# A change to a kernel

A Trainium2 kernel in raw Bass. Each change is traced through the code before it is run; then its result is given, and at the end why.

## The inputs

From the reference program:

~~~python
kernel_name = 'mk_gnn_ffn_d2_gnn_r32_c02d28'
~~~

The reference program's inputs, by name, type and shape:

~~~text
x: float32 [3125, 256]
src: int32 [50000]
dst: int32 [50000]
edge_attr_64: float32 [50000, 64]
L0_gnn_w1: float32 [256, 128]
L0_gnn_b1: float32 [128]
L0_gnn_w2: float32 [128, 256]
L0_gnn_b2: float32 [256]
L0_gnn_gcn_w: float32 [256, 1]
L0_gnn_gcn_b: float32 [1]
L0_ffn_W_gat: float32 [256, 16]
L0_ffn_att_src: float32 [4, 4]
L0_ffn_att_dst: float32 [4, 4]
L0_ffn_b_gat: float32 [16]
L0_ffn_ln_gamma: float32 [16]
L0_ffn_ln_beta: float32 [16]
L0_ffn_W1: float32 [4, 256, 512]
L0_ffn_b1: float32 [4, 512]
L0_ffn_W2: float32 [4, 512, 256]
L0_ffn_b2: float32 [4, 256]
L0_ffn_edge_index: int32 [2, 32768]
L1_gnn_W: float32 [256, 256]
L1_gnn_A: float32 [1, 576]
L1_ffn_gamma: float32 [256]
L1_ffn_beta: float32 [256]
L1_ffn_Wr: float32 [256, 8]
L1_ffn_br: float32 [8]
L1_ffn_W1: float32 [8, 256, 512]
L1_ffn_b1: float32 [8, 512]
L1_ffn_W2: float32 [8, 512, 256]
L1_ffn_b2: float32 [8, 256]
~~~

## The kernel

This version passes the check below. Parts that the changes do not touch are left out, as marked.

~~~python
from contextlib import ExitStack
import concourse.bass as bass
from concourse import mybir
F32 = mybir.dt.float32
BF16 = mybir.dt.bfloat16
I32 = mybir.dt.int32
ALU = mybir.AluOpType
ACT = mybir.ActivationFunctionType
AX_X = mybir.AxisListType.X
N = 3125
P = 125
J = N // P
D = 256
# ... lines 14 to 29 left out
G2 = 8
B2 = T2 // G2
S2 = 4
NE1 = 8
FE = 64
ZF = D + 3
UW = 6
SW = 10
QW = 128
# ... lines 39 to 53 left out
BANK = 512 // 3
SPLITS = (0, 6, 12, 18, 24, 26)
SPLIT_OF = [sum(i >= n for n in SPLITS[1:]) for i in range(BI)]
LP = -(-TW // 4)
# ... lines 58 to 64 stand in the diff
PARTS = (slice(0, SPLIT), slice(SPLIT, P))
ROUND = 12582912.0
EPS = 1e-5
BN = 6
NODE_GROUPS = tuple((j, min(j + 4, J)) for j in range(0, J, 4))
class Link:
    def __init__(self, eng, sem):
        self.eng, self.sem, self.n = eng, sem, 0
# ... lines 73 to 83 left out
class Memory:
# ... lines 85 to 93 left out
    def ps(self, name, shape, dt=F32):
        return self.ctx.enter_context(self.nc.psum_tensor(self.prefix + name, shape, dt))
    def sem(self, name):
        self.sems.append(self.nc.alloc_semaphore(self.prefix + name))
        return self.sems[-1]
def layernorm_stats(v, link, x, st, small, std, var_ready, n_var, std_ready):
# ... lines 100 to 106 left out
    link(v.tensor_tensor(b, st[:, :, 1], st[:, :, 4], ALU.subtract))
# ... lines 108 to 110 left out
    v.tensor_scalar(a, c, 1.0 / D, EPS, ALU.mult, ALU.add).then_inc(var_ready, 1)
    v.wait_ge(std_ready, n_var)
    link(v.reciprocal(rstd, std))
class NodeNorm:
    def __init__(self, m, scale=1.0, bias=EPS):
        self.scale, self.bias = scale, bias
        self.st = m.sb("norm_st", [P, J, BN])
        self.mv = m.sb("norm_mv", [P, J, 2])
        self.var = m.sb("norm_var", [P, J])
# ... lines 120 to 127 stand in the diff
            v.bn_stats(self.st[:, j, :], x[:, j, :]).then_inc(link.sem, 1)
        link.loop_end(j1 - j0)
        v.wait_ge(link.sem, link.n)
        for j in range(j0, j1):
# ... lines 132 to 134 left out
        v.tensor_scalar(self.var[:, j0:j1], self.mv[:, j0:j1, 1], self.scale, self.bias, ALU.mult, ALU.add).then_inc(self.var_ready, 1)
    def root(self, act, g):
        j0, j1 = NODE_GROUPS[g]
        act.wait_ge(self.var_ready, g + 1)
        act.activation(self.std[:, j0:j1], self.var[:, j0:j1], ACT.Sqrt).then_inc(self.std_ready, 1)
    def turn_over(self, v, link, g):
        j0, j1 = NODE_GROUPS[g]
        v.wait_ge(self.std_ready, g + 1)
        link(v.reciprocal(self.rstd[:, j0:j1], self.std[:, j0:j1]))
        v.scalar_tensor_tensor(self.shift[:, j0:j1], self.mv[:, j0:j1, 0], -1.0, self.rstd[:, j0:j1],
                               ALU.mult, ALU.mult).then_inc(self.rstd_ready, 1)
    def apply(self, act, xl, x, g):
        j0, j1 = NODE_GROUPS[g]
        act.wait_ge(self.rstd_ready, g + 1)
# ... lines 149 to 164 stand in the diff
        for j in range(j0, j1):
            ins = pe.transpose(ps[k][:, (j - j0) * P:(j - j0 + 1) * P], c.xl[:, j, k * 128:(k + 1) * 128], c.ident[0:P, 0:P])
        ins.then_inc(turned, 1)
def keep_warm(pe, c, ps, count):
    for _ in range(count):
        pe.matmul(ps[:], c.zeros_b[:], c.zeros_b[:].unsqueeze(1).broadcast_to([128, 4, 128]), start=True, stop=True)
def copy_group(act, c, ps, ps_free, turned, g, scaled=None):
    j0, j1 = NODE_GROUPS[g]
    for k in range(K):
        act.wait_ge(turned, g * K + k + 1)
        to, of = c.xt[:, k, j0 * P:j1 * P], ps[k][:, 0:(j1 - j0) * P]
# ... lines 176 to 179 left out
        ins.then_inc(ps_free, 1)
def three_parts(v, link, parts, rest, value):
    link(v.tensor_copy(parts[0], value))
    link(v.tensor_tensor(rest, value, parts[0], ALU.subtract))
    link(v.tensor_copy(parts[1], rest))
    link(v.tensor_tensor(rest, rest, parts[1], ALU.subtract))
    link(v.tensor_copy(parts[2], rest))
def constants(nc, c, io):
    with ExitStack() as ctx:
# ... lines 189 to 194 left out
        with nc.Block() as block:
            @block.sync
            def _(sp):
                whole, last, rest = LAST
                sp.dma_start(c.dst_pad[0:E1], io["dst"]).then_inc(c.padded, 16)
                sp.dma_start(c.src_pad[0:E1], io["src"]).then_inc(c.padded, 16)
                tiles = io["dst"][0:last * 4 * QW].rearrange("(p k q) -> p k q", k=4, q=QW)
                sp.dma_start(c.last_rows[0:whole], tiles[0:whole]).then_inc(c.last_in, 16)
                sp.wait_ge(filled, 1)
                sp.dma_start(c.last_rows[whole:last], tiles[whole:last]).then_inc(c.last_in, 16)
                sp.dma_start(c.last_rows[last:LP].rearrange("p k q -> p (k q)")[:, 0:rest],
                             io["dst"][last * 4 * QW:E1].unsqueeze(0)).then_inc(c.last_in, 16)
                for part in PARTS:
# ... lines 208 to 226 left out
class EdgeIds:
    def __init__(self, m):
# ... lines 229 to 231 left out
        self.ids_in, self.rows_ready, self.hi_ready, self.hi_out, self.turned = (
            m.sem("ids_" + n) for n in ("in", "rows_ready", "hi_ready", "hi_out", "turned"))
# ... lines 234 to 244 left out
    def tensor(self, pe, c, banks):
        pe.wait_ge(self.rows_ready, 1)
        for rows, bank in zip((self.rows_f[:, 0, :, :], self.rows_hi, self.rows_lo), banks):
            for b in range(C2):
                ins = pe.transpose(bank[:, b * R2:(b + 1) * R2], rows[:, b, :], c.ident[:])
        ins.then_inc(self.turned, 1)
# ... lines 251 to 257 left out
    def keep(self, v, banks):
        v.wait_ge(self.turned, 1)
        for to, bank in zip((self.src_i, self.dst_hi, self.dst_lo), banks):
            v.tensor_copy(to[:], bank[:, 0:T2])
def block_gcn(nc, c, io, keep, of_weights):
    with ExitStack() as ctx:
# ... lines 264 to 317 left out
        ps_gate = local.ps("ps_gate", [128, 512])
        ps_h, ps_turn, ps_warm = looked[0:2], looked[2:4], ps_gate
        w_in, turned, turn_free = m.sem("w_in"), m.sem("turned"), m.sem("turn_free")
# ... lines 321 to 330 left out
        var_ready, std_ready, shift_ready = m.sem("var_ready"), m.sem("std_ready"), m.sem("shift_ready")
# ... lines 332 to 339 left out
        spa_in, spa_ready, xl_ready = m.sem("spa_in"), m.sem("spa_ready"), m.sem("xl_ready")
# ... lines 341 to 343 left out
        with ExitStack() as edges:
# ... lines 345 to 352 left out
            with ExitStack() as early:
                f = Memory(nc, early, "gcn_")
# ... lines 355 to 369 left out
        c.xl = Memory(nc, keep).sb("xl_nodes", [P, J, D])
        ids = c.ids = EdgeIds(m)
        c.wts = ExpertWeights(nc, of_weights, "L0_ffn", NE0)
        ids.scratch(local)
        norm = NodeNorm(local)
        xl = local.sb("xl", [P, J, D])
# ... lines 376 to 381 stand in the diff
                sp.dma_start(gcn_w[:], io["L0_gnn_gcn_w"].rearrange("d o -> o d").broadcast_to([P, D])).then_inc(gcn_in, 16)
                sp.dma_start(gcn_b[:], io["L0_gnn_gcn_b"].unsqueeze(0).broadcast_to([P, 1])).then_inc(gcn_in, 16)
                sp.dma_start(w1[:], io["L0_gnn_w1"].rearrange("(k p) r -> p k r", p=128)).then_inc(gate_in, 16)
                sp.dma_start(w2[:], io["L0_gnn_w2"]).then_inc(gate_in, 16)
# ... lines 386 to 434 left out
            def _(act):
                act.wait_ge(var_ready, 1)
                act.activation(std[:, 0, :], small[:, 2, :], ACT.Sqrt).then_inc(std_ready, 1)
# ... lines 438 to 447 left out
                act.wait_ge(var_ready, 2)
                act.activation(std[:, 1, :], deg[:], ACT.Sqrt).then_inc(std_ready, 1)
# ... lines 450 to 453 left out
                def normed(j0, j1):
                    for j in range(j0, min(j1, J)):
                        act.activation(xl[:, j, :], c.x[:, j, :], ACT.Identity, bias=shift[:, j:j + 1],
                                       scale=small[:, 1, j:j + 1]).then_inc(xl_ready, 1)
                normed(0, AHEAD)
                act.wait_ge(spa_in, 1)
                act.activation(spa[:], hd_rest[:], ACT.Sigmoid).then_inc(spa_ready, 1)
                for g in range(groups + 2):
# ... lines 462 to 468 stand in the diff
            @block.tensor
            def _(pe):
                pe.wait_ge(whole_ready, 1)
                pe.matmul(looked[2][:, 0:J], c.ones[0:LP, :], whole[:], start=True, stop=True).then_inc(whole_summed, 1)
# ... lines 473 to 541 left out
                keep_warm(pe, c, ps_warm, 12)
                def product(g):
                    pe.wait_ge(turn_free, (g + 1) * K)
                    for j in range(*NODE_GROUPS[g]):
                        to = ps_h[j // HALF][:, (j % HALF) * HW:(j % HALF + 1) * HW]
                        for k in range(K):
# ... lines 548 to 554 stand in the diff
                product(groups - 1)
            @block.vector
            def _(v):
                link = Link(v, chain)
# ... lines 559 to 578 left out
                link(v.tensor_tensor(item_t[:], item_n[:], item_w[:], ALU.subtract))
# ... lines 580 to 587 left out
                layernorm_stats(v, link, c.x, st, small, std[:, 0, :], var_ready, 1, std_ready)
# ... lines 589 to 591 left out
                v.tensor_tensor(dst_rows[:], dst_rows[:], spread(w_base[:], 2, [128, I4, QW]), ALU.subtract).then_inc(dst_ready, 1)
# ... lines 593 to 627 left out
                def compare(i):
                    v.wait_ge(line_in[i % 3], 16 * (i // 3 + 1))
                    if i >= 2:
                        v.wait_ge(looked_up, i - 1)
                    v.tensor_scalar(hi_hot_t[:, i % 2, :], hi_lines[i % 3][0:P, :], c.col[0:P, 0:1], None,
                                    ALU.is_equal).then_inc(hot_t_ready, 1)
                to_nodes(1)
                v.tensor_scalar(deg[:], node_sum[:], 1.0, None, ALU.add).then_inc(var_ready, 1)
                v.wait_ge(gcn_in, 32)
                for j in range(J):
                    if j >= 2:
                        v.wait_ge(chain, link.n + j - 1)
                    v.scalar_tensor_tensor(prod[:, j % 2, :], c.x[:, j, :], small[:, 0, j:j + 1], gcn_w[:],
                                           ALU.subtract, ALU.mult, accum_out=h[:, j:j + 1]).then_inc(chain, 1)
# ... lines 642 to 650 left out
                v.wait_ge(std_ready, 2)
# ... lines 652 to 660 left out
                def find(i):
                    v.wait_ge(looked_up, i + 1)
                    v.tensor_tensor(found[:], looked[i % 4][:, 0:GI * J].rearrange("q (g j) -> q g j", j=J),
                                    lo_hot[:, span(i), 0:J], ALU.mult).then_inc(looked_free, 1)
                    v.wait_ge(looked_free, i + 1)
                    link(v.tensor_reduce(val[:, span(i)], found[:], AX_X, ALU.add))
                def split(n):
                    now = slice(SPLITS[n] * GI, SPLITS[n + 1] * GI)
                    link(v.tensor_copy(val_b[:, now, 0], val[:, now]))
                    link(v.tensor_tensor(val_rest[:, now], val[:, now], val_b[:, now, 0], ALU.subtract))
                    link(v.tensor_copy(val_b[:, now, 1], val_rest[:, now]))
                    link(v.tensor_tensor(val_rest[:, now], val_rest[:, now], val_b[:, now, 1], ALU.subtract))
                    v.tensor_copy(val_b[:, now, 2], val_rest[:, now]).then_inc(val_ready, 1)
                for i in range(BI):
                    if i + 1 < BI and i:
                        compare(i + 1)
                    find(i)
# ... lines 678 to 694 left out
                ids.keep(v, parts)
                v.wait_ge(spa_ready, 1)
                def update(g):
                    j0, j1 = NODE_GROUPS[g]
                    v.wait_ge(xl_ready, j1)
                    for j in range(j0, j1):
                        ins = v.scalar_tensor_tensor(grown[:, g % 2, j - j0, :], gate1[:], spa[:, j:j + 1], xl[:, j, :], ALU.add, ALU.mult)
# ... lines 702 to 704 left out
                    j0, j1 = half * HALF, min((half + 1) * HALF, J)
                    of = ps_h[half][0:P, 0:(j1 - j0) * HW].rearrange("p (j r) -> p j r", r=HW)
                    v.tensor_copy(c.h[:, j0:j1, :], of[:, :, 0:HF])
                    return v.tensor_copy(c.a_dst[:, j0:j1, :], of[:, :, HF:HW])
# ... lines 709 to 717 stand in the diff
                link(keep_h(1))
                v.sem_inc(h_table_ready, 1)
                link(v.tensor_reduce(c.most_of[0:P, :], c.h[:, :, HX:HF].rearrange("p j h -> p h j"), AX_X, ALU.max))
                v.sem_inc(most_in, 1)
def top2_gates(v, link, c, s, m2, exp_ready, exp_done):
# ... lines 723 to 726 left out
    def pick(i, score, t):
        link(v.tensor_reduce(t, score, AX_X, ALU.max))
        if i:
            v.tensor_tensor(m2.gap[:], t, top[:, 0, :], ALU.subtract).then_inc(exp_ready, 1)
# ... lines 731 to 754 left out
def block_gat_edges(nc, c, io):
    with ExitStack() as ctx:
        m = Memory(nc, ctx, "gat_edges_")
        src_i, dst_hi, dst_lo = c.ids.src_i, c.ids.dst_hi, c.ids.dst_lo
        lo_hot = m.sb("lo_hot", [Q2, S2, G2, J], BF16)
        hi_line = m.sb("hi_line", [P, 2, G2 * Q2], BF16)
        hi_hot_t = m.sb("hi_hot_t", [P, 2, G2 * Q2], BF16)
        hi_hot = m.sb("hi_hot", [Q2, 2, G2, P])
        payload = m.sb("payload", [Q2, 2, G2, J * HF])
        ring = m.sb("ring", [Q2, S2, G2, HF])
        a_dst_e = m.sb("a_dst_e", [Q2, 2, G2, HEADS])
        logit = m.sb("logit", [Q2, 2, 2, G2, HEADS])
        below = m.sb("below", [Q2, 2, G2, HEADS])
        found = m.sb("found", [Q2, 2, G2, HEADS, J])
# ... lines 769 to 779 left out
        turned = [m.ps(f"turned{i}", [Q2, T2]) for i in range(2)]
# ... lines 781 to 791 left out
        gathered = [m.sem(f"ge_gathered{i}") for i in range(S2)]
        some = lambda i, n: bass.ds(i, n) if not isinstance(i, int) else slice(i, i + n)
        with nc.Block() as block:
            @block.sync
            def _(sp):
                lines = c.hi_line_dram2.rearrange("(b e) -> b e", e=G2 * Q2)
                for s in range(2):
                    sp.dma_start(hi_line[:, s, :], lines[s:s + 1, :].broadcast_to([P, G2 * Q2])).then_inc(line_in[s], 16)
                for i, name in enumerate(("L0_ffn_b_gat", "L0_ffn_ln_gamma", "L0_ffn_ln_beta")):
                    sp.dma_start(params[:, i, :], io[name].unsqueeze(0).broadcast_to([P, HX])).then_inc(s_["par_in"], 16)
                def load(b, s):
                    sp.wait_ge(s_["hot_t_ready"], b * 2 + (s - 1))
                    sp.dma_start(hi_line[:, s, :], lines[bass.ds(b * 2 + s, 1), :].broadcast_to([P, G2 * Q2])).then_inc(line_in[s], 16)
# ... lines 805 to 813 left out
            def _(pool):
                for i in range(B2):
                    slot = i % S2
                    if i >= S2:
                        pool.wait_ge(s_["ring_free"], i - S2 + 1)
                    for u in range(G2):
                        at = bass.IndirectOffsetOnAxis(ap=src_i[:, i * G2 + u:i * G2 + u + 1], axis=0)
                        pool.indirect_dma_start(ring[:, slot, u, :], None, c.h_table, at).then_inc(gathered[slot], 16)
            @block.scalar
            def _(act):
# ... lines 824 to 829 left out
                act.wait_ge(s_["var_ready"], 1)
                act.activation(stat[:, 2, :], stat[:, 1, :], ACT.Sqrt).then_inc(s_["std_ready"], 1)
# ... lines 832 to 834 left out
            def _(pe):
# ... lines 836 to 844 left out
                def add_up(i, s, g0=0, g1=G2, seen=0):
                    pe.wait_ge(s_["payload_ready"], i + (1 + seen))
# ... lines 847 to 860 left out
                add_up(B2 - 1, 1, G2 // 2, G2, 1).then_inc(s_["all_summed"], 1)
            @block.vector
            def _(v):
# ... lines 864 to 868 left out
                def self_edges():
# ... lines 870 to 874 left out
                    v.tensor_tensor(own[:, 1, :, :], own[:, 0, :, :], own[:, 1, :, :], ALU.subtract).then_inc(s_["self_in"], 1)
# ... lines 876 to 882 left out
                def compare(s, seen):
                    v.wait_ge(line_in[s], seen)
                    v.tensor_scalar(hi_hot_t[:, s, :], hi_line[:, s, :], c.col[0:P, 0:1], None,
                                    ALU.is_equal).then_inc(s_["hot_t_ready"], 1)
                def low(i, slot):
                    v.tensor_tensor(lo_hot[:, slot, :, :], spread(dst_lo[:, some(i * G2, G2)], 2, [Q2, G2, J]),
                                    spread(lo_row, 1, [Q2, G2, J]), ALU.is_equal).then_inc(s_["lo_ready"], 1)
                def find(i, s, slot):
                    v.wait_ge(s_["lo_ready"], i + 1)
                    v.wait_ge(s_["looked_up"], i + 1)
                    for half in range(2):
                        ins = v.tensor_tensor(found[:, s, half * 4:half * 4 + 4, :, :],
                                              looked[s][:, half, 0:4 * J * HEADS].rearrange("q (g h j) -> q g h j", g=4, j=J),
                                              spread(lo_hot[:, slot, half * 4:half * 4 + 4, :], 2, [Q2, 4, HEADS, J]), ALU.mult)
                    ins.then_inc(s_["looked_free"], 1)
                    v.wait_ge(s_["looked_free"], i + 3)
                    v.tensor_reduce(a_dst_e[:, s, :, :], found[:, s, :, :, :], AX_X, ALU.add).then_inc(s_["found_done"], 1)
                def logits(i, s, slot, seen):
                    v.wait_ge(s_["found_done"], i + 1)
                    v.tensor_tensor(logit[:, s, 1, :, :], a_dst_e[:, s, :, :], spread(c.most[:], 1, [Q2, G2, HEADS]), ALU.add)
                    v.wait_ge(gathered[slot], seen)
                    v.tensor_tensor(logit[:, s, 0, :, :], ring[:, slot, :, HX:HF], a_dst_e[:, s, :, :], ALU.add).then_inc(s_["logit_chain"], 1)
                    v.wait_ge(s_["logit_chain"], i * 2 + 1)
                    v.scalar_tensor_tensor(logit[:, s, :, :, :], logit[:, s, :, :, :], 0.2, logit[:, s, :, :, :], ALU.mult, ALU.max).then_inc(s_["logit_chain"], 1)
                    v.wait_ge(s_["logit_chain"], i * 2 + 2)
                    v.tensor_tensor(below[:, s, :, :], logit[:, s, 0, :, :], logit[:, s, 1, :, :], ALU.subtract).then_inc(s_["exp_ready"], 1)
                def high(i, s):
                    v.wait_ge(s_["payload_free"], i + 1)
                    v.tensor_tensor(hi_hot[:, s, :, :], spread(dst_hi[:, some(i * G2, G2)], 2, [Q2, G2, P]),
                                    spread(hi_row, 1, [Q2, G2, P]), ALU.is_equal)
                def scale_rows(i, s, slot):
                    v.wait_ge(s_["exp_done"], i + 1)
                    v.tensor_tensor(rows[s][:, :, 0:HX].rearrange("q t (h e) -> q t h e", e=NE0), ring[:, slot, :, 0:HX].rearrange("q t (h e) -> q t h e", e=NE0),
                                    spread(rows[s][:, :, HX:HF], 3, [Q2, G2, HEADS, NE0]), ALU.mult).then_inc(s_["ring_free"], 1)
                def lay_out(i, s, slot, g0=0, g1=G2):
                    v.wait_ge(s_["ring_free"], i + 1)
                    v.tensor_tensor(payload[:, s, g0:g1, :].rearrange("q g (j f) -> q g j f", f=HF),
                                    spread(lo_hot[:, slot, g0:g1, :], 3, [Q2, g1 - g0, J, HF]),
                                    spread(rows[s][:, g0:g1, :], 2, [Q2, g1 - g0, J, HF]), ALU.mult).then_inc(s_["payload_ready"], 1)
                def payloads(i, s, slot):
                    scale_rows(i, s, slot)
# ... lines 924 to 947 stand in the diff
                lay_out(last, s, slot, 0, G2 // 2)
                lay_out(last, s, slot, G2 // 2, G2)
                v.wait_ge(s_["all_summed"], 1)
                summed = ps_sum[:, 0:J * HF].rearrange("p (j f) -> p j f", f=HF)
# ... lines 952 to 959 left out
                v.tensor_scalar(var, var, 1.0 / HX, EPS, ALU.mult, ALU.add).then_inc(s_["var_ready"], 1)
                link(v.tensor_tensor(a16, a16, spread(params[:, 1, :], 1, [P, J, HX]), ALU.mult))
                link(v.tensor_reduce(score[:], a16.rearrange("p j (h e) -> p j e h", e=NE0), AX_X, ALU.add))
                v.wait_ge(s_["std_ready"], 1)
# ... lines 964 to 967 left out
def route(v, link, c, experts, scratch, count_ready, counted, ps_cnt):
    e = experts
    count, triangle, before, size, start, run, used, slot, reset = scratch
# ... lines 971 to 977 left out
    link(v.tensor_tensor(run[:], run[:], chosen, ALU.subtract))
# ... lines 979 to 982 left out
    link(v.tensor_tensor(start[:], start[:], size[:], ALU.subtract))
    link(v.scalar_tensor_tensor(before[:], start[0:P, :], 128.0, ps_cnt[0:P, 0:e], ALU.mult, ALU.add))
    link(v.tensor_tensor(run[:], run[:], spread(before[:], 2, [P, e, J]), ALU.add))
    for i in range(2):
        link(v.tensor_tensor(used[:], run[:], c.pick[:, i, 0:e, :], ALU.mult))
        link(v.tensor_reduce(slot[:, i, :], used.rearrange("p e j -> p j e"), AX_X, ALU.add))
def expert_of_tile(v, link, c, experts, tiles, start, later, passed, expert_of, known):
    e = experts
    link(v.tensor_tensor(later[:], spread(start[0:1, 1:e], 1, [1, tiles, e - 1]),
                         spread(c.row[0:1, 0:tiles], 2, [1, tiles, e - 1]), ALU.is_le))
# ... lines 993 to 995 left out
def invert(v, link, c, tiles, slot, scratch, hots_ready, turned_back, ps_inv, rows_ready, meanwhile):
# ... lines 997 to 999 left out
    link(v.tensor_scalar(slot_t[:], flat(slot[:]), -63.5, 1.0 / 128, ALU.add, ALU.mult))
# ... lines 1001 to 1033 left out
class ExpertWeights:
# ... lines 1035 to 1053 left out
    def store_rows(self, sp, c):
        nodes = c.x_rows[1:N + 1, :].rearrange("(p j) d -> p j d", j=J)
        for part in PARTS:
            sp.dma_start(nodes[part], c.xl[part]).then_inc(self.x_out, 16)
        self.stored = 16 * len(PARTS)
def back_rows(c, i, g):
    j0, j1 = NODE_GROUPS[g]
    row = i * ROWS_I + 1 + g * 4 * P
    return c.y_rows[row:row + 4 * P, :].rearrange("(p j) d -> p j d", j=4)[:, 0:j1 - j0, :]
def add_backs(v, link, c, g, done, backs):
    j0, j1 = NODE_GROUPS[g]
# ... lines 1065 to 1072 left out
class ToOutput:
# ... lines 1074 to 1079 left out
        pass
    def begin_scalar(self, act):
        pass
    def begin_vector(self, v, link):
# ... lines 1084 to 1090 stand in the diff
    def sync(self, sp, gathered, x_ready):
        c, out = self.c, self.io["out"].rearrange("(w d) f -> d w f", d=P)
        for g, (j0, j1) in enumerate(NODE_GROUPS):
            for i, to in enumerate((c.xl, self.y_back)):
                for part in PARTS:
                    sp.dma_start(to[part, j0:j1, :], back_rows(c, i, g)[part]).then_inc(gathered[g], 16)
        for g, (j0, j1) in enumerate(NODE_GROUPS):
            sp.wait_ge(x_ready, g + 1)
            for part in PARTS:
                sp.dma_start(out[part, j0:j1, :], c.x[part, j0:j1, :]).then_inc(self.stored, 16)
        sp.wait_ge(self.stored, 16 * len(NODE_GROUPS) * len(PARTS))
    def vector(self, v, link, gathered, x_ready):
        c = self.c
        for g in range(len(NODE_GROUPS)):
            v.wait_ge(gathered[g], 16 * 2 * len(PARTS))
            add_backs(v, link, c, g, x_ready, (lambda j: c.xl[:, j, :], lambda j: self.y_back[:, j, :]))
class ToZ:
    def __init__(self, nc, c, io, m, banks):
        self.c, self.io, self.m = c, io, m
        self.turn, self.z_banks, (self.ps_w, self.ps_cols, self.ps_wa, self.warm, self.ps_a) = banks
        self.norm = NodeNorm(m)
        self.w = m.sb("z_w", [128, K, D])
        self.wt = m.sb("z_wt", [128, K, ZF - 1])
# ... lines 1114 to 1116 left out
        (self.w_in, self.a_turned, self.a_ready, self.w_turned, self.w_ready, self.wa_summed, self.wt_ready, self.turned, self.turn_free,
         self.z_summed, self.z_copied, self.kept, self.ones_set, self.ad_ready, self.ad_out) = (m.sem("z_" + n) for n in (
            "w_in", "a_turned", "a_ready", "w_turned", "w_ready", "wa_summed", "wt_ready", "turned", "turn_free",
            "z_summed", "z_copied", "kept", "ones_set", "ad_ready", "ad_out"))
        self.z_out = [m.sem(f"z_out{i}") for i in range(ZS)]
        c.tables.scratch(m, self.ps_a)
    def late(self, m):
        self.y_back = m.sb("y_back", [P, YS, 4, D])
        self.xt = m.sb("z_xt", [128, K, 2, 4 * P])
        self.z = m.sb("z", [P, ZS, 4, ZF])
# ... lines 1127 to 1142 left out
    def gpsimd(self, pool):
        self.c.tables.gpsimd(pool, self.c)
    def sync(self, sp, gathered, x_ready):
        c = self.c
        groups = len(NODE_GROUPS)
        def load(g):
            j0, j1 = NODE_GROUPS[g]
            if g >= YS:
                sp.wait_ge(x_ready, g - YS + 1)
            for i, to in enumerate((c.xl[:, j0:j1, :], self.y_back[:, g % YS, 0:j1 - j0, :])):
                for part in PARTS:
                    sp.dma_start(to[part], back_rows(c, i, g)[part]).then_inc(gathered[g], 16)
        def store(g):
            j0, j1 = NODE_GROUPS[g]
            sp.wait_ge(self.z_copied, j1)
            for part in PARTS:
                sp.dma_start(c.z_table.rearrange("(p j) f -> p j f", j=J)[part, j0:j1, :],
# ... lines 1160 to 1184 stand in the diff
                if j >= len(self.z_banks):
                    pe.wait_ge(self.z_copied, j - len(self.z_banks) + 1)
                for k in range(K):
# ... lines 1188 to 1202 stand in the diff
                act.wait_ge(self.z_summed, NODE_GROUPS[g - 2][1])
            for k in range(K):
                act.wait_ge(self.turned, g * K + k + 1)
                act.copy(self.xt[:, k, g % 2, 0:(j1 - j0) * P], self.turn[k][:, 0:(j1 - j0) * P]).then_inc(self.turn_free, 1)
        def keep(g):
            if g >= ZS:
                act.wait_ge(self.z_out[g % ZS], 16 * len(PARTS) * (g // ZS))
                act.wait_ge(self.kept, g - ZS + 1)
            for j in range(*NODE_GROUPS[g]):
                act.wait_ge(self.z_summed, j + 1)
                act.copy(self.z[:, g % ZS, j % 4, 1:ZF], self.z_banks[j % len(self.z_banks)][0:P, 0:ZF - 1]).then_inc(self.z_copied, 1)
        act.wait_ge(self.ones_set, 1)
# ... lines 1215 to 1225 stand in the diff
        v.wait_ge(self.a_turned, 1)
        v.tensor_copy(self.a_cols.rearrange("p s k -> p (s k)"), self.ps_cols[:, 0:2 * K]).then_inc(self.a_ready, 1)
    def vector(self, v, link, gathered, x_ready):
        c, norm, groups = self.c, self.norm, len(NODE_GROUPS)
        link(v.memset(c.most_of[:], -3e38))
# ... lines 1231 to 1237 stand in the diff
            v.tensor_copy(self.scores[:, :, j0:j1], self.z[:, g % ZS, 0:j1 - j0, D + 1:D + 3].rearrange("p j s -> p s j")).then_inc(self.kept, 1)
        for g in range(groups):
# ... lines 1240 to 1252 stand in the diff
def block_experts(nc, c, io, pre, experts, edge_table, wts, tail_of):
    hc = 4
    tiles = (2 * N + experts * 127) // 128
    up_w = K * hc * 128
    groups = len(NODE_GROUPS)
    assert tiles % XS == 0 and tiles % YB == 0
    with ExitStack() as ctx:
# ... lines 1260 to 1262 left out
        before = m.sb("before", [P, experts])
# ... lines 1264 to 1268 left out
        slot = m.sb("slot", [P, 2, J])
# ... lines 1270 to 1272 left out
        inv = m.sb("inv", [128, 2, tiles])
        second = m.sb("second", [128, 4, tiles])
        from_i = m.sb("from_i", [128, tiles], I32)
        to_i = m.sb("to_i", [128, tiles], I32)
        later = m.sb("later", [1, tiles, experts - 1])
        passed = m.sb("passed", [1, tiles])
        expert_of = m.sb("expert_of", [1, tiles], I32)
# ... lines 1280 to 1285 left out
        ps_x = [m.ps(f"ps_x{s}", [128, 512]) for s in range(2)]
        ps_h = [m.ps(f"ps_h{s}", [128, 512]) for s in range(2)]
        ps_y = [m.ps(f"ps_y{s}", [128, 512]) for s in range(2)]
        ps_cnt = m.ps("ps_cnt", [128, 512])
        ps_inv = m.ps("ps_inv", [128, 512])
        if edge_table is not None:
            chunks = tiles - 2
# ... lines 1293 to 1303 left out
        xs_turned, xs_t_ready, w1_ready, up_done, hidden_ready, down_done, y_ready = (
            m.sem(n) for n in ("xs_turned", "xs_t_ready", "w1_ready", "up_done", "hidden_ready", "down_done", "y_ready"))
        y_out = [m.sem(f"y_out{i}") for i in range(YB)]
        chain, x_ready, known = m.sem("chain"), m.sem("x_ready"), m.sem("known")
        gathered = [m.sem(f"gathered{i}") for i in range(groups)]
        tail = tail_of(nc, c, io, m, (ps_x, ps_h + ps_y, (*ps_y, ps_cnt, ps_h[1], ps_inv)))
        one = lambda t: bass.ds(t, 1) if not isinstance(t, int) else slice(t, t + 1)
# ... lines 1311 to 1319 left out
        with nc.Block() as block:
            @block.sync
            def _(sp):
# ... lines 1323 to 1338 left out
                for s in range(YB):
                    sp.wait_ge(y_out[s], 16 * (tiles // YB))
                tail.sync(sp, gathered, x_ready)
            @block.gpsimd
            def _(pool):
# ... lines 1344 to 1351 left out
                for t in range(tiles):
                    if t + XS < tiles:
                        pool.wait_ge(xs_turned, t + 1)
                        fetch(t + XS)
                    pool.wait_ge(y_ready, t + 3)
# ... lines 1357 to 1360 left out
                tail.gpsimd(pool)
            @block.tensor
            def _(pe):
# ... lines 1364 to 1366 left out
                for k in range(2 * J):
                    if k % J == 0:
                        pe.wait_ge(hots_ready, k // J + 1)
                    ins = pe.matmul(ps_inv[:, 0:2 * tiles], hot_r[:, k, :, :], hot_v[:, k, :, :], start=(k == 0), stop=(k == 2 * J - 1))
# ... lines 1371 to 1373 left out
                tail.begin_tensor(pe)
                def turn(t, s, seen):
                    pe.wait_ge(xs_in[s], seen)
# ... lines 1377 to 1388 left out
                def down(t, s):
                    e = pe.value_load(expert_of[0:1, one(t)], min_val=0, max_val=experts - 1)
                    pe.wait_ge(hidden_ready, t + 1)
                    pe.wait_ge(y_ready, t + 1)
# ... lines 1393 to 1396 left out
                turn(0, 0, 16)
# ... lines 1398 to 1400 left out
                turn(1, 1, 16)
                up(1, 1)
                def step(t, s, seen):
                    turn(t + 2, (s + 2) % XS, seen)
                    down(t, s % 2)
                    up(t + 2, s % 2)
                with pe.Fori(0, tiles // XS - 1) as b:
                    for s in range(XS):
                        step(b * XS + s, s, b * 16 + 16 * ((s + 2) // XS + 1))
                for s in range(2):
# ... lines 1411 to 1417 stand in the diff
                with act.Fori(0, tiles // 2) as b:
                    for s in range(2):
                        t = b * 2 + s
                        act.wait_ge(up_done, t + 1)
# ... lines 1422 to 1426 left out
                tail.scalar(act)
            @block.vector
            def _(v):
                link = Link(v, chain)
                v.sem_inc(y_ready, 2)
                v.sem_inc(down_done, 2)
                route(v, link, c, experts, (count, triangle, before, size, start, run, used, slot, reset), count_ready, counted, ps_cnt)
                def meanwhile():
                    expert_of_tile(v, link, c, experts, tiles, start, later, passed, expert_of, known)
                invert(v, link, c, tiles, slot, (slot_t, slot_r, pair, slot_t2, slot_r2, pair_2, hot_r, hot_t, hot_v, inv, second, from_i, to_i),
# ... lines 1437 to 1439 left out
                tail.begin_vector(v, link)
# ... lines 1441 to 1445 left out
                def turned(t, s):
# ... lines 1447 to 1454 left out
                def finish(t, s, stored):
                    e = v.value_load(expert_of[0:1, one(t)], min_val=0, max_val=experts - 1)
                    v.wait_ge(down_done, t + 3)
                    if not isinstance(stored, int) or stored:
                        v.wait_ge(y_out[s], stored)
                    v.tensor_tensor(y[:, s, :], ps_y[s % 2][:, 0:D], b2[:, bass.ds(e, 1), :].squeeze(1), ALU.add).then_inc(y_ready, 1)
                v.wait_ge(wts.w_in, wts.loaded)
                v.wait_ge(b1_ready, 1)
                for s in range(2):
                    weights(s, s)
                    turned(s, s)
                def step(t, s, stored, seen):
                    v.wait_ge(hidden_ready, t + 1)
                    weights(t + 2, s % 2)
                    turned(t + 2, s % 2)
                    finish(t, s, stored)
                    if edge_table is not None:
                        v.wait_ge(attr_in[s % 2], seen)
                        v.tensor_tensor(attr[:, s % 2, :, :], attr[:, s % 2, :, :], spread(attr_w[:], 1, [R1, qe, FE]),
                                        ALU.mult).then_inc(attr_mul, 1)
                        v.wait_ge(attr_mul, t + 1)
                        v.tensor_reduce(attr_out.rearrange("r (b q) -> r b q", q=qe)[:, one(t), :].squeeze(1),
                                        attr[:, s % 2, :, :], AX_X, ALU.add).then_inc(attr_done, 1)
# ... lines 1478 to 1482 left out
                last = tiles // YB - 1
# ... lines 1484 to 1504 left out
    def tensor(self, pe, c):
        pe.wait_ge(self.rows_in, 16 * I4)
        for k in range(I4):
            ins = pe.transpose(self.ps_a[:, k * 128:(k + 1) * 128], self.edge_rows[:, k, :], c.ident[:])
        ins.then_inc(self.rows_turned, 1)
    def vector(self, v, link, c):
        v.wait_ge(self.rows_in, 16 * I4)
        link(v.tensor_reduce(c.most_of[:, 1:2], self.edge_rows.rearrange("p k q -> p (k q)"), AX_X, ALU.max))
        v.wait_ge(self.rows_turned, 1)
        link(v.tensor_copy(self.edge[:], self.ps_a[:]))
# ... lines 1515 to 1517 left out
def block_windows(nc, c, io):
    with ExitStack() as ctx:
# ... lines 1520 to 1551 left out
        gathered = [m.sem(f"gathered{i}") for i in range(SW)]
# ... lines 1553 to 1555 left out
        with nc.Block() as block:
            @block.sync
            def _(sp):
# ... lines 1559 to 1571 left out
                sp.wait_ge(x_stored, 16 * len(PARTS))
# ... lines 1573 to 1575 left out
            def _(pool):
                for g in range(GW):
# ... lines 1578 to 1580 left out
                    for u in range(size(g)):
                        at = bass.IndirectOffsetOnAxis(ap=tab.src_i[:, g * UW + u:g * UW + u + 1], axis=0)
                        pool.indirect_dma_start(ring[:, s, u, :], None, c.z_table, at).then_inc(gathered[s], 16)
# ... lines 1584 to 1620 left out
            def _(v):
# ... lines 1622 to 1637 left out
                def compare(i, line, s, seen):
                    v.tensor_copy(ad_now[:, s, :, :], ad_b[:, some(i * GL, GL), :])
                    v.wait_ge(line_in[line], seen)
                    v.tensor_scalar(dst_hot_t[:, s, :], dst_line[0:P, line, :], c.col[0:P, 0:1], None,
                                    ALU.is_equal).then_inc(hot_t_ready, 1)
                def find(i, s):
                    v.wait_ge(looked_up, i + 1)
                    v.tensor_reduce(ad[:, some(i * GL, GL)], looked[s][:, 0:GL * 3].rearrange("q (g i) -> q g i", i=3),
                                    AX_X, ALU.add).then_inc(looked_free, 1)
# ... lines 1647 to 1661 left out
                def logits(g, s, half, seen):
                    now, n = some(g * UW, size(g)), size(g)
                    v.wait_ge(gathered[s], seen)
                    v.tensor_tensor(logit[:, half, 0:n], ring[:, s, 0:n, D + 1], ad[:, now], ALU.add).then_inc(small_chain, 1)
                    v.wait_ge(small_chain, g * 2 + 1)
                    v.scalar_tensor_tensor(lrelu[:, half, 0:n], logit[:, half, 0:n], 0.2, logit[:, half, 0:n], ALU.mult, ALU.max).then_inc(small_chain, 1)
                    v.wait_ge(small_chain, g * 2 + 2)
                    v.tensor_tensor(below[:, half, 0:n], lrelu[:, half, 0:n], cap[:, now], ALU.subtract).then_inc(below_ready, 1)
# ... lines 1670 to 1686 left out
                def step(g, k, seen):
                    s, half = (k + 1) % SW, (k + 1) % 2
                    pack, w0 = windows_of(g)
                    logits(g + 1, s, half, seen)
                    for u in range(UW):
                        add(g, k, u, pack, w0)
                        if u == 0:
                            v.wait_ge(ex_ready, g + 2)
                        if u < size(g + 1):
                            one_hot(g + 1, u, half)
# ... lines 1697 to 1708 left out
                v.wait_ge(x_in, 16 * len(PARTS))
# ... lines 1710 to 1714 left out
def block_router(nc, c, io):
    with ExitStack() as ctx:
        m = Memory(nc, ctx, "router_")
        norm = NodeNorm(m, 1.0 + EPS, EPS * EPS)
# ... lines 1719 to 1722 left out
        ps_turn = [m.ps(f"ps_turn{i}", [128, 512]) for i in range(2)]
        ps_r = m.ps("ps_r", [P, J * NE1])
        turned, turn_free, summed, gate_in, gate_out, chain = (
            m.sem(n) for n in ("turned", "turn_free", "summed", "gate_in", "gate_out", "chain"))
# ... lines 1727 to 1730 left out
        with nc.Block() as block:
            @block.sync
            def _(sp):
# ... lines 1734 to 1738 left out
                sp.wait_ge(norm.xl_ready, J)
# ... lines 1740 to 1753 left out
            def _(pe):
                def product(g):
                    pe.wait_ge(turn_free, (g + 1) * K)
# ... lines 1757 to 1770 left out
                product(len(NODE_GROUPS) - 1).then_inc(summed, 1)
# ... lines 1772 to 1843 left out
def kernel(**inputs):
# ... lines 1845 to 1850 left out
    for name in _INS:
        a = _np.ascontiguousarray(inputs[name])
        arrays[f"in_{name}_dram"] = a
        io[name] = nc.dram_tensor(f"in_{name}_dram", a.shape, _mybir.dt.from_np(a.dtype), kind="ExternalInput").ap()
    io["out"] = nc.dram_tensor("out_dram", (N, D), F32, kind="ExternalOutput").ap()
# ... lines 1856 to 1858 left out
~~~

## The check

Each version is built for the chip and then run in the instruction-level simulator with its race detector on. The run must end, and the outputs must be finite and agree with the reference within bounds. A version can fail by a data race, a semaphore race, a deadlock, NaN or inf, wrong values, a read of memory that it has not written, or a refusal by the build. The simulator fills memory that was never written with NaN and refuses most reads of bytes that still belong to an earlier tile.

## Change 1, to the kernel above

~~~diff
--- before.py
+++ after.py
@@ -58,7 +58,7 @@
 LAST = (LP - 2, LP - 1, E1 - (LP - 1) * 4 * QW)
 XS = 4
 YB = 4
-YS = 3
+YS = 4
 ZS = 4
 ROWS_I = 4096
 SPLIT = 112
@@ -120,8 +120,8 @@
         self.std = m.sb("norm_std", [P, J])
         self.rstd = m.sb("norm_rstd", [P, J])
         self.shift = m.sb("norm_shift", [P, J])
-        self.var_ready, self.std_ready, self.rstd_ready, self.xl_ready = (
-            m.sem("norm_" + n) for n in ("var_ready", "std_ready", "rstd_ready", "xl_ready"))
+        self.var_ready, self.std_ready, self.rstd_ready, self.xl_ready, self.late_ready = (
+            m.sem("norm_" + n) for n in ("var_ready", "std_ready", "rstd_ready", "xl_ready", "late_ready"))
     def begin(self, v, link, x, g):
         j0, j1 = NODE_GROUPS[g]
         for j in range(j0, j1):
@@ -149,16 +149,16 @@
         for j in range(j0, j1):
             act.activation(xl[:, j, :], x[:, j, :], ACT.Identity, bias=self.shift[:, j:j + 1],
                            scale=self.rstd[:, j:j + 1]).then_inc(self.xl_ready, 1)
-    def end(self, v, link, xl, x, g):
+    def end(self, v, link, xl, x, g, ready=None):
         j0, j1 = NODE_GROUPS[g]
         v.wait_ge(self.std_ready, g + 1)
         link(v.reciprocal(self.rstd[:, j0:j1], self.std[:, j0:j1]))
         for j in range(j0, j1):
             v.tensor_scalar(xl[:, j, :], x[:, j, :], self.mv[:, j, 0:1], self.rstd[:, j:j + 1],
-                            ALU.subtract, ALU.mult).then_inc(self.xl_ready, 1)
-def turn_group(pe, c, ps, xl_ready, ps_free, turned, g):
+                            ALU.subtract, ALU.mult).then_inc(ready or self.xl_ready, 1)
+def turn_group(pe, c, ps, xl_ready, ps_free, turned, g, others=0):
     j0, j1 = NODE_GROUPS[g]
-    pe.wait_ge(xl_ready, j1)
+    pe.wait_ge(xl_ready, j1 - others)
     for k in range(K):
         if g:
             pe.wait_ge(ps_free, (g - 1) * K + k + 1)
@@ -376,6 +376,7 @@
         c.xt = local.sb("xt", [128, K, N])
         grown = local.sb("grown", [P, 2, 4, D])
         groups = len(NODE_GROUPS)
+        early = groups - 2
         with nc.Block() as block:
             @block.sync
             def _(sp):
@@ -462,7 +463,7 @@
                     normed(AHEAD + 4 * g, AHEAD + 4 * g + 4)
                     if g < groups:
                         norm.root(act, g)
-                    if 1 <= g <= groups:
+                    if 1 <= g <= early:
                         norm.apply(act, c.xl, c.x, g - 1)
                     if g >= 2:
                         copy_group(act, c, ps_turn, turn_free, turned, g - 2)
@@ -548,7 +549,10 @@
                             ins = pe.matmul(to[0:P], c.xt[:, k, j * P:(j + 1) * P], w_gat[:, k, :], start=(k == 0), stop=(k == K - 1))
                     ins.then_inc(h_summed, 1)
                 for g in range(groups):
-                    turn_group(pe, c, ps_turn, norm.xl_ready, turn_free, turned, g)
+                    if g < early:
+                        turn_group(pe, c, ps_turn, norm.xl_ready, turn_free, turned, g)
+                    else:
+                        turn_group(pe, c, ps_turn, norm.late_ready, turn_free, turned, g, NODE_GROUPS[early][0])
                     keep_warm(pe, c, ps_warm, 3)
                     if g:
                         product(g - 1)
@@ -709,9 +713,10 @@
                 for g in range(groups):
                     update(g)
                     norm.begin(v, link, c.x, g)
-                    if g:
+                    if 1 <= g <= early:
                         norm.turn_over(v, link, g - 1)
-                norm.turn_over(v, link, groups - 1)
+                for g in range(early, groups):
+                    norm.end(v, link, c.xl, c.x, g, norm.late_ready)
                 v.wait_ge(h_summed, HALF // 4)
                 keep_h(0)
                 v.wait_ge(h_summed, groups)
@@ -924,24 +929,23 @@
                     high(i, s)
                     lay_out(i, s, slot)
                 def step(i, k, rounds):
-                    compare((k + 1) % 2, rounds * (16 * S2 // 2) + 16 * ((k + 1) // 2 + 1))
+                    logits(i, k % 2, k % S2, rounds * (16 * G2) + 16 * G2)
+                    if not isinstance(i, int) or i + 2 < B2:
+                        compare(k % 2, rounds * (16 * S2 // 2) + 16 * (k // 2 + 2))
                     low(i + 1, (k + 1) % S2)
-                    find(i, k % 2, k % S2)
-                    logits(i, k % 2, k % S2, rounds * (16 * G2) + 16 * G2 * (k // S2 + 1))
-                    if not isinstance(i, int) or i:
-                        payloads(i + (-1), (k - 1) % 2, (k - 1) % S2)
+                    find(i + 1, (k + 1) % 2, (k + 1) % S2)
+                    payloads(i, k % 2, k % S2)
                 compare(0, 16)
+                compare(1, 16)
                 low(0, 0)
+                find(0, 0, 0)
                 self_edges()
-                step(0, 0, 0)
                 with v.Fori(0, B2 // S2 - 1) as b:
-                    for k in range(1, S2 + 1):
+                    for k in range(S2):
                         step(b * S2 + k, k, b)
-                for k in range(1, S2 - 1):
+                for k in range(S2 - 1):
                     step(B2 - S2 + k, k, B2 // S2 - 1)
                 last, s, slot = B2 - 1, (B2 - 1) % 2, (B2 - 1) % S2
-                find(last, s, slot)
-                payloads(last - 1, 1 - s, slot - 1)
                 high(last, s)
                 logits(last, s, slot, 16 * G2 * (B2 // S2))
                 scale_rows(last, s, slot)
@@ -1084,7 +1088,7 @@
         pass
     def gpsimd(self, pool):
         pass
-    def tensor(self, pe, y_ready, seen):
+    def tensor(self, pe, y_ready, seen, gathered):
         pass
     def scalar(self, act):
         pass
@@ -1160,25 +1164,22 @@
                              self.z[part, g % ZS, 0:j1 - j0, :]).then_inc(self.z_out[g % ZS], 16)
         for g in range(groups):
             load(g)
-            if g >= 4:
-                store(g - 4)
-        for g in range(groups - 4, groups):
+        for g in range(groups):
             store(g)
         sp.wait_ge(self.ad_ready, 1)
         sp.dma_start(c.ad_dram.rearrange("(p j) -> p j", j=J), self.scores[:, 1, :]).then_inc(self.ad_out, 16)
         sp.wait_ge(self.ad_out, 16)
         for s in range(ZS):
             sp.wait_ge(self.z_out[s], 16 * len(PARTS) * len(range(s, groups, ZS)))
-    def tensor(self, pe, y_ready, seen):
+    def tensor(self, pe, y_ready, seen, gathered):
         c, groups = self.c, len(NODE_GROUPS)
         for k in range(K):
             for f in range(K):
                 ins = pe.matmul(self.ps_wa[:, 2 * k:2 * k + 2], self.w[:, f, k * 128:(k + 1) * 128], self.a_cols[:, :, f],
                                 start=(f == 0), stop=(f == K - 1))
         ins.then_inc(self.wa_summed, 1)
-        c.tables.tensor(pe, c)
         pe.wait_ge(y_ready, seen)
-        keep_warm(pe, c, self.warm, 24)
+        early = groups - 2
         def product(g):
             pe.wait_ge(self.turn_free, (g + 1) * K)
             for j in range(*NODE_GROUPS[g]):
@@ -1188,15 +1189,22 @@
                     ins = pe.matmul(self.z_banks[j % len(self.z_banks)][0:P, 0:ZF - 1], self.xt[:, k, g % 2, j % 4 * P:(j % 4 + 1) * P], self.wt[:, k, :],
                                     start=(k == 0), stop=(k == K - 1))
                 ins.then_inc(self.z_summed, 1)
+        pe.wait_ge(self.wt_ready, 1)
+        pe.wait_ge(gathered[0], 16 * 2 * len(PARTS))
+        keep_warm(pe, c, self.ps_wa, 32)
         for g in range(groups):
-            turn_group(pe, c, self.turn, self.norm.xl_ready, self.turn_free, self.turned, g)
+            if g < early:
+                turn_group(pe, c, self.turn, self.norm.xl_ready, self.turn_free, self.turned, g)
+            else:
+                turn_group(pe, c, self.turn, self.norm.late_ready, self.turn_free, self.turned, g, NODE_GROUPS[early][0])
+            keep_warm(pe, c, self.ps_wa, 4)
             if g:
                 product(g - 1)
-            else:
-                pe.wait_ge(self.wt_ready, 1)
         product(groups - 1)
+        c.tables.tensor(pe, c)
     def scalar(self, act):
         c, norm, groups = self.c, self.norm, len(NODE_GROUPS)
+        early = groups - 2
         def turn_back(g):
             j0, j1 = NODE_GROUPS[g]
             if g >= 2:
@@ -1215,11 +1223,11 @@
         for g in range(groups + 3):
             if g < groups:
                 norm.root(act, g)
-            if 1 <= g <= groups:
+            if 1 <= g <= early:
                 norm.apply(act, c.xl, c.x, g - 1)
             if 2 <= g <= groups + 1:
                 turn_back(g - 2)
-            if g >= 3:
+            if 3 <= g < early + 3:
                 keep(g - 3)
     def begin_vector(self, v, link):
         c = self.c
@@ -1231,7 +1239,15 @@
         v.memset(self.z[:, :, :, 0:1], 1.0).then_inc(self.ones_set, 1)
         v.wait_ge(self.wa_summed, 1)
         v.tensor_copy(self.wt[:, :, D:D + 2], self.ps_wa[:, 0:2 * K].rearrange("p (k s) -> p k s", k=K)).then_inc(self.wt_ready, 1)
-        c.tables.vector(v, link, c)
+        early = groups - 2
+        def take(g):
+            if g >= ZS:
+                v.wait_ge(self.z_out[g % ZS], 16 * len(PARTS) * (g // ZS))
+            for j in range(*NODE_GROUPS[g]):
+                v.wait_ge(self.z_summed, j + 1)
+                if j == NODE_GROUPS[early][0]:
+                    v.wait_ge(self.z_copied, j)
+                v.tensor_copy(self.z[:, g % ZS, j % 4, 1:ZF], self.z_banks[j % len(self.z_banks)][0:P, 0:ZF - 1]).then_inc(self.z_copied, 1)
         def keep(g):
             j0, j1 = NODE_GROUPS[g]
             v.wait_ge(self.z_copied, j1)
@@ -1240,13 +1256,16 @@
             v.wait_ge(gathered[g], 16 * 2 * len(PARTS))
             add_backs(v, link, c, g, x_ready, (lambda j: c.xl[:, j, :], lambda j: self.y_back[:, g % YS, j % 4, :]))
             norm.begin(v, link, c.x, g)
-            if g:
+            if 1 <= g <= early:
                 norm.turn_over(v, link, g - 1)
-            if g >= ZS:
-                keep(g - ZS)
-        norm.turn_over(v, link, groups - 1)
-        for g in range(groups - ZS, groups):
+        for g in range(early, groups):
+            norm.end(v, link, c.xl, c.x, g, norm.late_ready)
+        for g in range(early):
             keep(g)
+        for g in range(early, groups):
+            take(g)
+            keep(g)
+        c.tables.vector(v, link, c)
         v.wait_ge(self.kept, groups)
         v.sem_inc(self.ad_ready, 1)
         link(v.tensor_reduce(c.most_of[0:P, 0:1], self.scores[:, 0, :], AX_X, ALU.max))
@@ -1411,7 +1430,7 @@
                     step(tiles - XS + s, s, 16 * (tiles // XS))
                 for s in range(2):
                     down(tiles - 2 + s, s)
-                tail.tensor(pe, y_ready, tiles + 2)
+                tail.tensor(pe, y_ready, tiles + 2, gathered)
             @block.scalar
             def _(act):
                 tail.begin_scalar(act)
~~~

### Trace

1. Hunks, in order.
- `YS = 4`: `y_back` grows from 3 to 4 slots, 4*256*4 = 4096 bytes per partition.
- `NodeNorm` gains `late_ready`; `end` takes `ready`; `turn_group` takes `others`.
- GCN: `early = groups - 2`; scalar `apply`, tensor `turn_group` and vector `turn_over`/`end` are split there.
- GAT edges: `step` is reordered, with a new prologue and tail.
- `ToOutput.tensor` and `ToZ.tensor` take `gathered`.
- ToZ sync: all loads, then all stores.
- ToZ tensor: `tables.tensor` moves last; warming writes `ps_wa`.
- ToZ scalar: `apply` and `keep` for groups 0..4 only.
- ToZ vector: new `take`, `keep` after the loop, `tables.vector` last.
- The call passes `gathered`.

2. Constants. J = 25, so `NODE_GROUPS` has 7 groups, the last being (24, 25). `early` = 5 and `NODE_GROUPS[early][0]` = 20. In GCN the name `early` was an ExitStack, but that `with` sits inside the earlier `edges` scope and `Memory(nc, early, ...)` received the object itself. Rebinding later harms no printed use.

3. GCN norm counts. Scalar applies groups 0..4, so `xl_ready` reaches 20. `turn_group` for 0..4 waits 4..20. Vector `end(5)` and `end(6)` raise `late_ready` to 4 and 5; PE waits 24-20 = 4 and 25-20 = 5. `turn_over` still covers 0..4, matching `rstd_ready` waits 1..5. Each of the two semaphores keeps one incrementing engine.

4. Is `rstd` or `mv` stale in `end`? The reciprocal is inside `link(...)`. `mv` was read by the `var` instruction whose increment led scalar to raise `std_ready`, and `end` waits `std_ready` at g+1. Ordered. Legality: `tensor_scalar` with two [P, 1] fp32 scalars, all in SBUF, is legal.

5. GCN cycle? Scalar `root(6)` needs `begin(6)`, which vector reaches after `turn_over(4)` (std_ready 5, given at scalar g=4). `end(6)` needs std_ready 7 from scalar g=6. At g=6 scalar also has `copy_group(4)`, needing xl_ready 20 from `apply(4)` at g=5. At g=7 `copy_group(5)` needs `end(5)`, which needs only `root(5)`. No cycle.

6. GAT `compare`. Prologue compares 0 and 1, each waiting 16, given by the two initial line DMAs. `step(i)` compares i+2: with i = 4r+k, the wait is 32r + 16*(k//2+2). For i=0 this is 32 on line 0; for i=3, 48 on line 1 (tile 5, third load). Both are right. `load` for line 2b+s waits `hot_t_ready` at 2b+s-1, meaning compare of tile two earlier. The tail has i = B2-4, B2-3, B2-2; the guard skips only the last, so B2 compares occur.

7. Does compare(i+2) overwrite `hi_hot_t` under PE? The slot was read by lookup i. `find(i)` ran in the previous step (or prologue) and waited `looked_up` at i+1. Closed by that wait.

8. `low` and `find`. `low(i+1)` overwrites slot (i+1)%4, last read by `lay_out(i-3)`, earlier on the same engine. `find(i+1)` waits lo_ready i+2, looked_up i+2 and looked_free i+4. The bias of 2 must have been given before `find(0)`, now ahead of `self_edges()`. That increment is in left-out lines; nothing printed puts it inside `self_edges`.

9. PE order around lookups is left out. The printed order still allows a comparison: before payloads(i), the old vector stream had compare(i+2) and find(i+1), and the new has both. Before find(i+1), the old stream needed compare(i+2) and payloads(i-1). The new stream also gives both, in step i and step i-1. So a PE sequence feasible before remains feasible in steady state. Only `find(0)` against `self_edges` rests on hidden lines.

10. `logits`. The gather wait is `rounds*(16*G2)+16*G2` on slot k: round r gives (r+1)*128, right. `logits(i)` waits found_done i+1 from the previous step. It overwrites `below[s]` and `logit[s]` of tile i-2, whose exp was waited by `scale_rows(i-2)`. It lets scalar write `rows[s]` only after `lay_out(i-2)`: `payloads(i-1)` precedes it, and that `scale_rows`/`lay_out` path follows `lay_out(i-2)` on an in-order engine. The tail does `find(last)` in step B2-2, then logits with 128*(B2//4). Loop trips 0..B2/4-2 with k=0..3, then k=0..2, cover 0..B2-2 once.

11. ToZ loads. load(4) enters slot 0 after x_ready 1; load(6) enters slot 2 after x_ready 3. Vector's first loop needs no store now, so the loads-first order does not block. `gathered[0]` gets 2*2*16 = 64, which is PE's new wait.

12. Warming bank. `ps_wa` is the third of the tuple, `ps_cnt`, and is not in `z_banks` (`ps_h + ps_y`) nor `turn` (`ps_x`). Its last reader is the vector copy raising `wt_ready`, and PE waits `wt_ready` before the first `keep_warm`. The Trainium skill's PSUM page raises a collision for two engines in one bank and quadrant; this wait excludes it.

13. ToZ run. At g=6 scalar does `root(6)`, `turn_back(4)`, `keep(3)`: z_copied 16. At g=7 `turn_back(5)` needs turned 11 from late_ready 4; vector gets there with std_ready 6. Then `keep(4)` waits z_out[0] 32 and kept 1. Store(0) waits z_copied 4 after loads that need x_ready 3, and vector `keep(0)` follows `end(6)`, whose std_ready 7 came at g=6. PE product(4) waits z_copied 13..16, available. z_copied becomes 20. At g=8 `turn_back(6)` needs turned 13, z_summed 20 and late_ready 5, all reachable.

14. Vector `take`. take(5) waits z_out[1] 32, from store(1) (z_copied 8). At j=20 it waits `z_copied` 20, so scalar increments are all in before vector's first. Does PE overwrite a bank being read? Product j=24 uses bank 0 and waits z_copied 21, after vector's j=20 copy. Products 20..23 wait 17..20, scalar's copies. Slot 1 was read by vector's own `keep(1)`; `keep(5)` waits z_copied 24 before reading. take(6) uses slot 2 behind z_out[2] 32. `kept` ends at 7. Vector copies PSUM to SBUF fp32, legal.

15. Tables. PE `tables.tensor` follows product(6), which needs take(5); `tables.vector` comes after take(6), so no cycle. `ps_a` is `ps_inv`, which the loop does not touch. Consumers in pool or sync are left out, but no printed main-loop wait depends on them. `most_of` column 1 is written after the linked memset as before.

16. Space. 4096 bytes more with the total not formable; a small risk, as is one more semaphore per norm.

17. Weighing. No printed line yields a fault. The riskiest access is the `z_copied` hand-over from scalar to vector with bank 0 reused, closed by `v.wait_ge(self.z_copied, j)` at j=20 and PE's wait for 21. The residual doubt is `find(0)` ahead of `self_edges`, and memory space. The forecast is a pass.

Verdict before the run: it passes the check (chance of passing: 80 in 100).

### Result

The version failed with a data race.

~~~text
RaceCondition: Single-core race (core 0)
WRITE(L0_ffn_z) without proper synchronization with prior op READ(L0_ffn_z) which is DVE instruction #1253, but this WRITE is only synchronized with DVE instructions through #1252.
Prior Instruction I-7281 : DVE TensorCopy wait:S[L0_ffn_z_z_copied]>=8 out=[dt.float32@L0_ffn_z_scores_set+4:[[50, 125], [25, 2], [1, 4]]] in=[dt.float32@L0_ffn_z_set+1293:[[4144, 125], [1, 2], [259, 4]]]  update:S[L0_ffn_z_kept]++1
Current Instruction I-7291 : DVE TensorCopy wait:S[L0_ffn_z_z_copied]>=20 out=[dt.float32@L0_ffn_z_set+1037:[[4144, 125], [1, 258]]] in=[dt.float32@L0_ffn_ps_h0_set:[[512, 125], [1, 258]]]  update:S[L0_ffn_z_z_copied]++1
~~~

## Trying a fix

I-7281 is `keep(1)` on DVE: it waits `z_copied` 8 and reads `z` at +1293 = 1036 + 257, slot 1. I-7291 is `take(5)` at j=20: it writes from +1037, slot 1 again, after waiting `z_copied` 20. That count includes scalar's `keep(4)`, which waited `kept` 1, so it proves only `keep(0)` complete, likely the #1252 of the message; #1253 is `keep(1)`. Queue order on DVE does not complete the read. The change moved the copy into `take` without scalar's line `act.wait_ge(self.kept, g - ZS + 1)`. The repair must supply a wait for `kept` 2 before group 5's write and `kept` 3 before group 6's, whose slot 2 `keep(2)` reads. Inside `take`, under `g >= ZS`, one line serves both.

~~~diff
--- before.py
+++ after.py
@@ -1244,4 +1244,5 @@
             if g >= ZS:
                 v.wait_ge(self.z_out[g % ZS], 16 * len(PARTS) * (g // ZS))
+                v.wait_ge(self.kept, g - ZS + 1)
             for j in range(*NODE_GROUPS[g]):
                 v.wait_ge(self.z_summed, j + 1)
~~~

`take(5)` now waits for `keep(1)` and `take(6)` for `keep(2)`, both earlier in the same queue, so no cycle can form. The later increments of `kept` come from DVE after the counted ones, so the wait is no semaphore race. No memory or semaphore is added. What remains is a fault hidden behind this one: the late `tables.tensor` and `tables.vector`, whose partners are partly unprinted. Chance of passing: 87 in 100.

The patched version passed the check.

The pass confirms that the missing `kept` wait was the fault, and shows none hidden behind it; the patched version was not run on a chip. The patch cures the fault and takes back no part of the change. It only makes `take(5)` and `take(6)` wait for reads issued earlier in the same queue. The try says that the repair must also supply `kept` 3 before group 6's write; that is more than is needed. Before `take(6)`, `keep(5)` waits for `z_copied` 24, and the last four of those increments come from vector copies issued after `keep(2)`, so that wait already covers the read of slot 2. Only the wait for `kept` 2 before `take(5)` closes the reported race.

## Why change 1 failed

The rule that decides the case comes from the message: issue order on the vector engine does not count as completion. A write into a slot needs a wait or an explicit drain that proves the slot's last read finished, even when both run on that engine.

Before the change, scalar `keep` wrote these slots for groups 5 and 6 too, and its `act.wait_ge(self.kept, g - ZS + 1)` protected them.

On a chip, harm is unlikely. The Trainium skill's VectorE page describes a pipeline flush after each operation; its measured hazard is read-after-write and vanishes with one intervening operation. Here `keep(2)` to `keep(4)` intervene and the hazard is write-after-read. Not run on a chip.

The trace in hindsight. Step 14 went wrong. It reached the exact slot, "Slot 1 was read by vector's own `keep(1)`", then turned to whether `keep(5)` waits before reading. The write-after-read pair was closed by being on one engine, with no wait named.

The printed code showed the gap. Scalar `keep` opens with two waits, on `z_out` and on `kept`; `take` copies the first and drops the second. Step 13 had already computed that scalar `keep(4)` waits only for `kept` 1, one short of what slot 1 needs.

Step 17's "No printed line yields a fault" is therefore false. The two waits that it names at the hand-over do close the reuse of PSUM bank 0, but they say nothing of the read of `z` slot 1. Steps 8 and 10 also lean on vector order ("earlier on the same engine", "in-order engine") without naming a wait; the patched version keeps those lines and passes, so no fault is shown there.

To carry over. When a ring-slot write moves from one engine to the engine that also reads the slot, go through every wait of the old writer, and drop one only where another wait or an explicit drain already proves the same. Check that some semaphore value met before the write, or an explicit drain, proves that the last reader of that slot completed, since this race detector does not accept vector issue order.
